# A change to a kernel

A Trainium2 kernel in raw Bass. Each change is traced through the code before it is run; then its result is given, and at the end why.

## The inputs

The reference program's inputs, by name, type and shape:

~~~text
x: float32 [2, 1024, 256]
cond_1024: float32 [2, 256]
L0_cond_Wx: float32 [256, 256]
L0_cond_Wh: float32 [256, 256]
L0_cond_b: float32 [256]
L0_ffn_shared_w1: float32 [1024, 256]
L0_ffn_shared_w2: float32 [256, 1024]
L0_ffn_experts_w1: float32 [8, 1024, 256]
L0_ffn_experts_w2: float32 [8, 256, 1024]
L0_ffn_gate_w: float32 [8, 256]
~~~

## The kernel

This version passes the check below. Parts that the changes do not touch are left out, as marked.

~~~python
from contextlib import ExitStack
import numpy as np
import concourse.bass as bass
from concourse import mybir
F32 = mybir.dt.float32
F16 = mybir.dt.float16
BF16 = mybir.dt.bfloat16
U32 = mybir.dt.uint32
ALU = mybir.AluOpType
ACT = mybir.ActivationFunctionType
AX = mybir.AxisListType
P = 128
B, T, D = 2, 1024, 256
HID = 1024
E = 8
SHARED = 0
TOP = 2
K = D // P
Q = HID // P
NTOK = B * T
C = P // B
L = T // C
COLS = C * B
# ... lines 24 to 27 left out
EXPECTED_SAME = P * K * (COLS - B)
TILES = NTOK // P
SLOT_TILES = (TOP * NTOK + E * (P - 1)) // P
COMMON_TILES = SLOT_TILES // 4 * 4 + 1
LOOPED = COMMON_TILES // 4 * 4 - 4
ALL_TILES = TILES + SLOT_TILES
META = 4
ROW = D + META
SORT_RING = 8
# ... lines 37 to 43 stand in the diff
MATRIX = WCOLS // 2
CHUNK = BANK
CHUNKS = WCOLS // CHUNK
WIDE = 2 * CHUNK
WIDES = WCOLS // WIDE
FFNS = E + 1
EXPONENT = 14
STATE_SCALE = float(2 ** EXPONENT)
LEAST_MAX = 2.0 ** -40
EXPONENT_MASK = 0x7F800000
SCALE_BITS = float((EXPONENT + 2 * 127) << 23)
UP_UNSCALE = 2.0 ** (-2 * EXPONENT)
HIDDEN_SCALE = 1.0 / D
DOWN_UNSCALE = D * 2.0 ** (-2 * EXPONENT)
# ... lines 58 to 75 stand in the diff
    with ctx:
        def sb(name, shape, dt=F32):
            return ctx.enter_context(nc.sbuf_tensor(name, shape, dt))
        def sem(name):
            return ctx.enter_context(nc.semaphore(name))
        sorted_rows = nc.dram_tensor("sorted_rows", [SLOT_TILES, P, ROW], F32).ap()
        sorted_slots = sorted_rows.rearrange("t p r -> (t p) r")
        w_slots = sb("w_slots", [P, FFNS * CHUNKS + 2, CHUNK])
        w_split = w_slots[:].rearrange("p s c -> p (s c)").bitcast(F16)
        chunk_bound = sb("chunk_bound", [P, FFNS, CHUNKS])
        chunk_bound_all = sb("chunk_bound_all", [P, FFNS, CHUNKS])
        bound = sb("bound", [P, FFNS, 2])
        w_pow = sb("w_pow", [P, FFNS, 2])
        w_scale = sb("w_scale", [P, FFNS, 2])
        ffn_scales = sb("ffn_scales", [P, 3, FFNS])
        tile_scales = sb("tile_scales", [P, ALL_TILES, 3])
        states = sb("states", [P, K, L + 1, COLS])
        space = sb("space", [P, SPACE])
        xT = space[:, 0:K * NTOK].rearrange("p (k n) -> p k n", k=K)
        xproj = space[:, K * NTOK:2 * K * NTOK].rearrange("p (k n) -> p k n", k=K)
        recurrence_w = sb("recurrence_w", [P, 2, K, D])
        wx_sb, wh_sb = recurrence_w[:, 0], recurrence_w[:, 1]
# ... lines 98 to 100 left out
        before = sb("before", [P, P])
# ... lines 102 to 113 left out
        at = [0]
        def carve(*shape):
            n = int(np.prod(shape))
            v = space[:, at[0]:at[0] + n]
            at[0] += n
            assert at[0] <= SPACE
# ... lines 120 to 126 left out
        after_rows = at[0]
        at[0] = RING * ROW
        onehot = carve(TOP, TILES, E)
        picked = carve(TILES, E)
        earlier = carve(E, TILES)
        per_tile = carve(E, TILES)
        running = carve(E, TILES)
        restart = carve(E, TILES)
        slot_of = carve(E, TILES)
        assert at[0] <= after_rows
        at[0] = after_rows
        ys = carve(RING, D)
        magnitudes = ys[:, 2:4].rearrange("p u d -> p (u d)").bitcast(BF16)
        hidden = carve(HID)
        hidden_rows = [v.bitcast(F16).rearrange("p (s n) -> p s n", s=2) for v in (
            recurrence_w[:].rearrange("p a k n -> p (a k n)"), carve(HID))]
        hiddenT = carve(2 * Q * P).bitcast(F16).rearrange("p (b s q n) -> p b s q n", b=2, s=2, q=Q)
        x_res = carve(2, D)
        slots_u = carve(TILES, TOP).bitcast(U32)
        meta = carve(TILES, META)
        sorted_meta = carve(SLOT_TILES, META)
        expert_of = carve(SLOT_TILES)
        chosen_here = carve(RING)
        expert_u = carve(SLOT_TILES).bitcast(U32)
# ... lines 151 to 154 left out
        n_drift = K * (COLS - B)
        drift = hidden[:, 0:n_drift].rearrange("p (k n) -> p k n", k=K)
        drift_ok = hidden[:, n_drift:2 * n_drift].rearrange("p (k n) -> p k n", k=K)
        routing_at = at[0]
        logits = carve(TILES, E)
        best_from = at[0]
# ... lines 161 to 165 left out
        masked = space[:, best_from:best_from + TOP * TILES * E].rearrange("p (t e) -> p t e", e=E)
        filled = logits.rearrange("p t e -> p (t e)").rearrange("p (e t) -> p e t", e=E)
        tiles_of = carve(E)
        tiles_upto = carve(E)
        base = carve(E)
        slots = carve(TOP, TILES)
        ended = carve(SLOT_TILES, E)
        is_expert = ended
        differs = space[:, routing_at:routing_at + SLOT_TILES - 1]
        scale_parts = space[:, routing_at:routing_at + SLOT_TILES * E].rearrange("p (t e) -> p t e", e=E)
        Z = [[ctx.enter_context(nc.psum_tensor(f"z{p}{m}", [P, BANK], F32)) for m in range(K)] for p in range(2)]
        PY = [ctx.enter_context(nc.psum_tensor(f"py{u}", [P, BANK], F32)) for u in range(2)]
        ahead = [Z[0], Z[1], PY]
        PX, PX1 = (ctx.enter_context(nc.psum_tensor(f"px{u}", [P, BANK], F32)) for u in range(2))
# ... lines 180 to 185 stand in the diff
        x_res_in = [sem(f"x_res_in{u}") for u in range(2)]
        xs_in = [sem(f"xs_in{u}") for u in range(RING)]
        consts = sem("consts")
        identity_ok, pad_ok = sem("identity_ok"), sem("pad_ok")
        xproj_mm, xproj_ok = sem("xproj_mm"), sem("xproj_ok")
        z_mm = [sem(f"z_mm{m}") for m in range(K)]
        h_ok = [sem(f"h_ok{k}") for k in range(K)]
        start_ok_general = sem("start_ok_general")
        z_mm_general = [sem(f"z_mm_general{m}") for m in range(K)]
        h_ok_general = [sem(f"h_ok_general{k}") for k in range(K)]
        drift_counted, drift_summed, drift_known = sem("drift_counted"), sem("drift_summed"), sem("drift_known")
        guess_ok = sem("guess_ok")
        x_hi_general, x_lo_general, up_mm_general, logits_general = (
            sem(n) for n in "x_hi_general x_lo_general up_mm_general logits_general".split())
        tiles_ok = sem("tiles_ok")
        logits_mm, gap_ok, tanh_ok, picked_ok, prefix_mm, prefix_read, routed = (
            sem(n) for n in "logits_mm gap_ok tanh_ok picked_ok prefix_mm prefix_read routed".split())
        chain = sem("chain")
        x_hi_ok, x_lo_ok, up_mm, hidden_ok, h_hi_ok, h_lo_ok, down_mm, y_ok = (
            sem(n) for n in "x_hi_ok x_lo_ok up_mm hidden_ok h_hi_ok h_lo_ok down_mm y_ok".split())
        turned = [[sem(f"turned_{part}{p}") for p in range(2)] for part in ("hi", "lo")]
        row_mm, row_hi, row_ok, row_copied = sem("row_mm"), sem("row_hi"), sem("row_ok"), sem("row_copied")
        sorted_ok = [sem(f"sorted_ok{u}") for u in range(SORT_RING)]
        meta_in, idx_ok, idx_step = sem("meta_in"), sem("idx_ok"), sem("idx_step")
        stored = [sem(f"stored{u}") for u in range(RING)]
        added = [sem(f"added{u}") for u in range(RING)]
        padded, padded_out = sem("padded"), sem("padded_out")
        pool_waited, sp_waited, act_waited = sem("pool_waited"), sem("sp_waited"), sem("act_waited")
        block = ctx.enter_context(nc.Block())
        GENERAL_ROUNDS = C - EXACT_ROUNDS
        def outs_of(t):
            return 16 * (t // RING) if t >= RING else None
        def column(k, j):
            return states[:, k, bass.ds(j, 1), :].rearrange("p a n -> p (a n)")
# ... lines 220 to 226 stand in the diff
            return w_slots[:, 2 * c + 2:2 * c + 4].rearrange("p s c -> p (s c)"), high, low, w_scale[:, f, m:m + 1]
        x_tiles = x_rows.rearrange("(t p) d -> t p d", p=P)
# ... lines 229 to 241 stand in the diff
            sp.dma_start(out[NTOK:NTOK + P, :], pad_row[:, 0:D]).then_inc(padded_out, 16)
            def tile_of(dram, t):
                return dram[bass.ds(t, 1), :, :].rearrange("a p d -> (a p) d")
            def turn(g, p):
                for part, ready in ((0, h_hi_ok), (1, h_lo_ok)):
                    sp.wait_ge(ready, g * HALVES + HALVES)
                    sp.sem_inc(sp_waited, 1)
                    if part == 0 and not (isinstance(g, int) and g < AHEAD):
                        sp.wait_ge(down_mm, g - 1)
                        sp.sem_inc(sp_waited, 1)
                    sp.dma_start_transpose(hiddenT[:, p, part], hidden_rows[p][:, part]).then_inc(turned[part][p], 16)
            sorted_x = sorted_rows.rearrange("t p r -> (t p) r").bitcast(F16).rearrange("(t p) r -> t p r", p=P)
            def load(t, u):
                sp.wait_ge(up_mm, (t + (TILES - RING + 1)) * HALVES)
                sp.sem_inc(sp_waited, 1)
                sp.dma_start_transpose(x16[:, u].rearrange("p a k n -> p (a k) n"),
                                       sorted_x[bass.ds(t, 1), :, 0:2 * D].rearrange("a p d -> (a p) d")).then_inc(xs_in[u], 16)
            def load_meta(start, tiles):
                sp.dma_start(sorted_meta[:, bass.ds(start, tiles)],
                             sorted_rows[bass.ds(start, tiles), :, D:D + META].rearrange("t p r -> p t r")).then_inc(meta_in, 16)
            for g in range(TILES):
                turn(g, g % 2)
                if g == TILES - 3:
                    for u in range(SORT_RING):
                        sp.wait_ge(sorted_ok[u], 16 * TOP * TILES // SORT_RING)
# ... lines 267 to 269 left out
                elif g > TILES - 3:
# ... lines 271 to 274 left out
            with sp.Fori(1, LOOPED // RING) as i:
                for u in range(RING):
                    turn(i * RING + (TILES + u), u % 2)
                    load(i * RING + (RING + u), u)
                    if u == 0:
                        sp.wait_ge(idx_ok, i + 1)
                        sp.sem_inc(sp_waited, 1)
                        load_meta(i * RING + RING, RING)
            for t in range(LOOPED, COMMON_TILES):
# ... lines 284 to 286 left out
                if t == LOOPED:
                    sp.wait_ge(idx_ok, LOOPED // RING + 1)
                    load_meta(LOOPED + RING, SLOT_TILES - LOOPED - RING)
            used = sp.value_load(used_u[0:1, 0:1], min_val=1, max_val=SLOT_TILES)
            with sp.If(used > COMMON_TILES):
                for t in range(COMMON_TILES, SLOT_TILES):
                    turn(TILES + t, t % 2)
            for t in range(COMMON_TILES, SLOT_TILES):
                sp.wait_ge(xs_in[t % RING], 16 * (t // RING + 1))
        @block.gpsimd
        def _(pool):
# ... lines 298 to 310 left out
                               allow_small_or_imprecise_dtypes=True).then_inc(consts, 1)
            nc.gpsimd.iota(iota_outs[:], pattern=[[16, SLOT_TILES // RING + 1], [0, RING]], base=0,
                           channel_multiplier=0, allow_small_or_imprecise_dtypes=True).then_inc(consts, 1)
            pool.wait_ge(pad_ok, 1)
            nc.gpsimd.iota(pad_row[:, D:D + 1], pattern=[[1, 1]], base=NTOK, channel_multiplier=1,
                           allow_small_or_imprecise_dtypes=True).then_inc(pad_ok, 2)
            def waited(semaphore, value):
                pool.wait_ge(semaphore, value)
# ... lines 319 to 327 stand in the diff
                                               P, bass.bass_isa.ReduceOp.max).then_inc(bound_all_ok, 1)
            for n in range(len(BOUND_BATCHES) - 1):
                reduce_bounds(n)
            reduce_bounds(len(BOUND_BATCHES) - 1)
            pool.wait_ge(routed, 1)
            pool.wait_ge(padded, 16)
            for t in range(TILES):
# ... lines 335 to 337 left out
                for k in range(TOP):
                    nc.gpsimd.indirect_dma_start(
                        out=sorted_slots, out_offset=bass.IndirectOffsetOnAxis(slots_u[:, t, k:k + 1], 0),
# ... lines 341 to 345 left out
            pool.wait_ge(tiles_ok, 1)
            used = pool.value_load(used_u[0:1, 0:1], min_val=1, max_val=SLOT_TILES)
            def add(t):
# ... lines 349 to 352 left out
                elif t:
# ... lines 354 to 358 left out
                nc.gpsimd.indirect_dma_start(
                    out=out, out_offset=bass.IndirectOffsetOnAxis(token_idx[:, t:t + 1], 0),
                    in_=ys[:, u], in_offset=None, compute_op=ALU.add).then_inc(added[u], 16)
            def all_added(end):
                for t in range(end - RING, end):
# ... lines 364 to 372 left out
                    add(t)
                all_added(SLOT_TILES)
        @block.vector
        def _(dve):
            links = [0]
            def link(instruction):
                links[0] += 1
# ... lines 380 to 386 stand in the diff
            nc.vector.tensor_scalar(guess[:, 0, :, 0:B], states[:, :, 0, 0:B], MAX_F16, -MAX_F16,
                                    ALU.min, ALU.max).then_inc(guess_ok, 1)
            def next_start(h, count, started):
# ... lines 390 to 398 stand in the diff
                dve.wait_ge(bound_all_ok, n + 1)
                flat = lambda v: v[:, start:end].rearrange("p f m -> p (f m)")
                link(nc.vector.tensor_reduce(flat(bound), chunk_bound_all[:, start:end].rearrange(
                    "p f (m s) -> p (f m) s", m=2), AX.X, ALU.max))
                link(nc.vector.tensor_scalar_max(flat(bound), flat(bound), LEAST_MAX))
                link(nc.vector.tensor_scalar(flat(w_pow).bitcast(U32), flat(bound).bitcast(U32),
                                             EXPONENT_MASK, None, ALU.bitwise_and))
                link(nc.vector.tensor_scalar(flat(w_scale).bitcast(U32), flat(w_pow).bitcast(U32),
                                             -1.0, SCALE_BITS, ALU.mult, ALU.add))
                nc.vector.tensor_scalar_mul(ffn_scales[:, 0, start:end], w_pow[:, start:end, 0], UP_UNSCALE)
                nc.vector.tensor_scalar_mul(ffn_scales[:, 1, start:end], w_scale[:, start:end, 0], HIDDEN_SCALE)
                link(nc.vector.scalar_tensor_tensor(ffn_scales[:, 2, start:end], w_pow[:, start:end, 0],
                                                    DOWN_UNSCALE, w_pow[:, start:end, 1], ALU.mult, ALU.mult))
            def split(c, high_by_act=False):
                whole, high, low, scale = wide(c)
                if c:
                    dve.wait_ge(split_ok, c)
                if high_by_act:
                    dve.wait_ge(high_ok, highs_by_act.index(c) + 1)
                else:
                    link(nc.vector.tensor_scalar(high, whole, scale, None, ALU.mult))
                nc.vector.scalar_tensor_tensor(low, whole, scale, high, ALU.mult, ALU.subtract).then_inc(split_ok, 1)
            def split_upto(end):
                for c in range(split_done[0], end):
# ... lines 423 to 435 stand in the diff
            def states_low(g, ready=x_hi_ok, done=x_lo_ok):
                dve.wait_ge(ready, g + 1)
                nc.vector.scalar_tensor_tensor(x16[:, g % RING, 1], states[:, :, g + 1], STATE_SCALE, x16[:, g % RING, 0],
                                               ALU.mult, ALU.subtract).then_inc(done, 1)
            for g in range(2):
                states_low(g)
            for k in range(K):
                dve.wait_ge(h_ok[k], SPECULATIVE_ROUNDS * L)
            link(nc.vector.tensor_sub(drift, states[:, :, L, 0:COLS - B], states[:, :, 0, B:COLS]))
# ... lines 445 to 451 left out
            with dve.If(same != EXPECTED_SAME):
                next_start(h_ok, SPECULATIVE_ROUNDS * L, start_ok_general)
                with dve.Fori(1, GENERAL_ROUNDS) as r:
                    next_start(h_ok_general, r * L, start_ok_general)
# ... lines 456 to 459 left out
            def hidden_low(g, p, n, h):
# ... lines 461 to 464 left out
                nc.vector.scalar_tensor_tensor(
                    hidden_rows[p][:, 1, half], hidden[:, half],
                    tile_scales[:, bass.ds(g, 1), 1:2].rearrange("p a n -> p (a n)"),
# ... lines 468 to 472 left out
            def shared_y(g):
# ... lines 474 to 478 left out
                nc.vector.scalar_tensor_tensor(ys[:, u], PY[u % 2][:, 0:D], tile_scales[:, g, 2:3], x_res[:, u % 2],
                                               ALU.mult, ALU.add).then_inc(y_ok, 1)
            def index(n, arrived, tiles=RING):
                def column(source, j):
                    return source[:, bass.ds(n * RING, tiles), j:j + 1].rearrange("p t a -> p (t a)")
                def here(source):
                    return source[:, bass.ds(n * RING, tiles)]
                gate = chosen_here[:, 0:tiles]
                dve.wait_ge(meta_in, arrived)
# ... lines 488 to 494 left out
                nc.vector.tensor_mul(here(y_scale), gate, tile_scales[:, bass.ds(n * RING + TILES, tiles), 2:3].rearrange(
                    "p t a -> p (t a)")).then_inc(idx_ok, 1)
            def route_gap():
                dve.wait_ge(logits_mm, 1)
                link(nc.vector.tensor_copy(logits, PX[:, 0:TILES * E].rearrange("p (t e) -> p t e", e=E)))
                for t in range(TILES):
                    last = nc.vector.max(best[:, t], logits[:, t])
                link(last)
                nc.vector.tensor_sub(gap, best[:, :, 1], best[:, :, 0]).then_inc(gap_ok, 1)
            def route_best():
                for t in range(TILES):
                    last = nc.vector.max_index(best_at[:, t], best[:, t], logits[:, t])
                link(last)
            def route_choice():
                for k in range(TOP):
                    last = nc.vector.tensor_copy(chosen[:, k], best_at[:, :, k])
                link(last)
                dve.wait_ge(consts, 6)
                for k in range(TOP):
                    last = nc.vector.tensor_tensor(
                        onehot[:, k], chosen[:, k].unsqueeze(2).broadcast_to([P, TILES, E]),
                        iota_e[:].unsqueeze(1).broadcast_to([P, TILES, E]), ALU.is_equal)
                link(last)
# ... lines 518 to 539 left out
            def route_rows():
# ... lines 541 to 547 left out
                for k in range(TOP):
                    last = nc.vector.tensor_mul(masked[:, k * TILES:(k + 1) * TILES], onehot[:, k], slot_of.rearrange("p e t -> p t e"))
                link(last)
                nc.vector.tensor_copy(hr[:, :, D:ROW], meta[:, 0:SORT_RING])
                link(nc.vector.tensor_reduce(slots.rearrange("p k t -> p (k t)"), masked, AX.X, ALU.add))
                for k in range(TOP):
                    last = nc.vector.tensor_copy(slots_u[:, :, k], slots[:, k])
                last.then_inc(routed, 1)
            def route_tiles():
                link(nc.vector.tensor_reduce(expert_of, ended, AX.X, ALU.add))
                link(nc.vector.tensor_tensor(differs, expert_of[:, 1:SLOT_TILES], expert_of[:, 0:SLOT_TILES - 1], ALU.not_equal))
                link(nc.vector.scalar_tensor_tensor(differs, expert_of[:, 1:SLOT_TILES], float(E), differs, ALU.is_ge, ALU.max))
                dve.wait_ge(consts, 7)
                nc.vector.scalar_tensor_tensor(neighbour_out[:, 1:SLOT_TILES], differs, 16.0, iota_outs[:, 0:SLOT_TILES - 1],
                                               ALU.mult, ALU.add)
                link(nc.vector.tensor_scalar_min(expert_of, expert_of, float(E - 1)))
                nc.vector.tensor_scalar_add(expert_u, expert_of, 1.0)
                link(nc.vector.tensor_tensor(is_expert, expert_of.unsqueeze(2).broadcast_to([P, SLOT_TILES, E]),
                                             iota_e[:].unsqueeze(1).broadcast_to([P, SLOT_TILES, E]), ALU.is_equal))
            def route_scales():
                for n in range(3):
                    link(nc.vector.tensor_mul(scale_parts, is_expert,
                                              ffn_scales[:, n, 1:FFNS].unsqueeze(1).broadcast_to([P, SLOT_TILES, E])))
                    last = nc.vector.tensor_reduce(tile_scales[:, TILES:ALL_TILES, n], scale_parts, AX.X, ALU.add)
                    if n < 2:
                        link(last)
                last.then_inc(tiles_ok, 1)
# ... lines 575 to 580 left out
            for g in range(1, TILES):
# ... lines 582 to 586 left out
                    states_low(g + AHEAD)
                if sorting:
                    row_low(row)
                hidden_low(g, g % 2, n, 1)
                if sorting:
                    row_low(row + 1)
                if g == 1:
                    route_gates()
# ... lines 595 to 613 stand in the diff
            for t in range(RING):
                expert(t, t, 16 * ((t + TILES) // 2))
                if t < AHEAD:
                    shared_y(t + TILES - AHEAD)
                if t % AHEAD == 0:
                    index(t // AHEAD, 16)
            with dve.Fori(1, LOOPED // RING) as i:
                for u in range(RING):
# ... lines 622 to 624 left out
            for t in range(LOOPED, COMMON_TILES):
                expert(t, t % RING, 16 * ((t + TILES) // 2))
                if t == LOOPED + AHEAD:
                    index(LOOPED // RING + 1, 16 * (LOOPED // RING + 1), SLOT_TILES - LOOPED - RING)
            used = dve.value_load(used_u[0:1, 0:1], min_val=1, max_val=SLOT_TILES)
            with dve.If(used > COMMON_TILES):
                for t in range(COMMON_TILES, SLOT_TILES):
                    expert(t, t % RING, 16 * ((t + TILES) // 2))
# ... lines 633 to 641 stand in the diff
            def next_start(m):
                return states[:, m, 0, B:COLS]
            def project_out(i, m):
# ... lines 645 to 656 stand in the diff
                            nc.scalar.activation(next_start(m), ahead[i % 3][m][:, u * COLS:(u + 1) * COLS - B], ACT.Tanh,
                                                 bias=bias_sb[:, m:m + 1]).then_inc(h_ok[m], 1)
# ... lines 659 to 669 stand in the diff
                        act.wait_ge(z[m], i * 2 + (r * L + u + 1))
                        if starts_next and u == 1:
                            nc.scalar.activation(next_start(m), Z[p][m][:, u * COLS:(u + 1) * COLS - B], ACT.Tanh).then_inc(h[m], 1)
                        else:
                            nc.scalar.activation(column(m, i * 2 + u + 1), Z[p][m][:, u * COLS:(u + 1) * COLS], ACT.Tanh).then_inc(h[m], 1)
                    if find_at is not None:
                        act.wait_ge(h[0], i * 2 + (r * L + u + 1))
                        find_bound(i * (2 * chunks) + (find_at + u * chunks), chunks)
            def shared_rows(g, done):
# ... lines 679 to 695 stand in the diff
            for k in range(K):
                act.wait_ge(h_ok[k], r * L + 2)
# ... lines 698 to 707 stand in the diff
                with act.Fori(0, GENERAL_ROUNDS) as r:
                    with act.Fori(0, L // 4) as j:
                        for p in range(2):
                            step_pair(z_mm_general, h_ok_general, r, j * 2 + p, p)
                for k in range(K):
                    act.wait_ge(h_ok_general[k], GENERAL_ROUNDS * L)
                for g in range(2):
                    shared_rows(g, x_hi_general)
                act.wait_ge(up_mm_general, 2 * HALVES)
            def tile_scale(g, n):
                return tile_scales[:, bass.ds(g, 1), n:n + 1].rearrange("p a n -> p (a n)")
# ... lines 719 to 737 left out
            def store(g):
                u = g % RING
                act.wait_ge(y_ok, g + 1)
                nc.scalar.dma_start(out_tiles[g], ys[:, u]).then_inc(stored[u], 16)
                if g + 2 < TILES:
                    nc.scalar.dma_start(x_res[:, u % 2], x_tiles[g + 2]).then_inc(x_res_in[u % 2], 16)
            def sorted_y(t, u, outs, indexed):
# ... lines 745 to 751 left out
                nc.scalar.mul(ys[:, u], PY[u % 2][:, 0:D], y_scale[:, bass.ds(t, 1)]).then_inc(y_ok, 1)
# ... lines 753 to 760 left out
            for g in range(1, TILES):
                row = 2 * (g - 1 - SORT_FROM)
                sorting = 0 <= row < TILES
                n = 16 * (g // 2) if g >= 2 else None
                hidden_half(g, g % 2, n, 0)
                if g + AHEAD < TILES:
                    shared_rows(g + AHEAD, x_hi_ok)
                elif g + 1 == TILES:
                    act.wait_ge(tiles_ok, 1)
                if sorting:
                    sort_row(row)
# ... lines 772 to 783 stand in the diff
                if g > AHEAD:
                    store(g - AHEAD - 1)
            def expert(t, u, n, outs, indexed):
                hidden_half(t + TILES, u % 2, n, 0)
                hidden_half(t + TILES, u % 2, n, 1)
                if isinstance(t, int) and t <= AHEAD:
                    store(TILES - AHEAD - 1 + t)
                if not (isinstance(t, int) and t < AHEAD):
# ... lines 792 to 796 left out
            with act.Fori(2, LOOPED // RING) as i:
# ... lines 798 to 812 left out
        def _(pe):
            pe.wait_ge(consts, 1)
            for _ in range(WARM_UP):
                nc.tensor.matmul(PX1[:, 0:P], ones[:], ones[:], start=True, stop=True)
            pe.wait_ge(wx_in, 16)
            def project(i, m):
                for n, (start, end) in enumerate(ARRIVALS):
                    if i == start:
                        pe.wait_ge(x_in[n], 16)
                if i >= 3:
                    pe.wait_ge(h_ok[m], 2 * (i - 2))
                for k in range(K):
                    last = nc.tensor.matmul(ahead[i % 3][m][:, 0:BLOCK], wx_sb[:, k, m * P:(m + 1) * P],
                                            xT[:, k, i * BLOCK:(i + 1) * BLOCK], start=k == 0, stop=k == K - 1)
                last.then_inc(xproj_mm, 1)
            def guess_step(i, u):
                if u == 0:
                    pe.wait_ge(xproj_ok, (i + 1) * K)
                if i or u:
                    for k in range(K):
                        pe.wait_ge(h_ok[k], i * 2 + u)
                for k in range(K):
                    for m in range(K):
                        last = nc.tensor.matmul(ahead[i % 3][m][:, u * COLS:(u + 1) * COLS], wh_guess[:, k, m * P:(m + 1) * P],
# ... lines 837 to 850 stand in the diff
            pe.wait_ge(xproj_ok, K * BLOCKS)
            def inject(p, i, m):
                nc.tensor.matmul(Z[p][m][:, 0:BLOCK], identity[:], xproj[:, m, bass.ds(i * BLOCK, BLOCK)],
                                 start=True, stop=True)
            def inject_first():
                for m in range(K):
                    inject(0, 0, m)
            def router(start, end):
                for t in range(start, end):
                    for k in range(K):
                        last = nc.tensor.matmul(PX[:, t * E:(t + 1) * E], states[:, k, t + 1], gate_sb[:, k],
                                                start=k == 0, stop=k == K - 1)
                return last
            def up_half(u, f, h, done):
                for k in range(K):
                    for x_part, part in ((0, 0), (0, 1), (1, 0)):
                        last = nc.tensor.matmul(Z[u % 2][h][:], x16[:, u, x_part, k], weight(f, k * HID + h * BANK, BANK, part),
                                                start=k == 0 and x_part == 0 and part == 0,
                                                stop=k == K - 1 and x_part == 1)
                last.then_inc(done, 1)
            def pair(z, h, r, i, p, first=False, final=False, route=False):
                chained = isinstance(r, int) or not first
                for u in range(2):
                    for k in range(K):
                        if k == 0 and (chained or u):
                            pe.wait_ge(h[0], i * 2 + (r * L + u))
                        for m in range(K):
                            if k + m == 1 and (chained or u) and (m == 1) == (u == 1):
                                pe.wait_ge(h[1], i * 2 + (r * L + u))
                            last = nc.tensor.matmul(Z[p][m][:, u * COLS:(u + 1) * COLS], wh_sb[:, k, m * P:(m + 1) * P],
                                                    column(k, i * 2 + u), start=False, stop=k == K - 1, skip_group_check=True)
                            if k == K - 1:
                                last.then_inc(z[m], 1)
# ... lines 884 to 887 left out
            def round_(z, h, r):
                for i in range(2):
                    pair(z, h, r, i, i, first=i == 0)
                with pe.Fori(1, L // 4 - 1) as j:
                    for p in range(2):
                        pair(z, h, r, j * 2 + p, p)
                for i in range(L // 2 - 2, L // 2):
                    pair(z, h, r, i, i % 2, final=i == L // 2 - 1)
            for r in range(1, SPECULATIVE_ROUNDS - 1):
                inject_first()
                round_(z_mm, h_ok, r)
            pe.wait_ge(gate_in, 16)
            inject_first()
            for i in range(L // 2):
                pair(z_mm, h_ok, SPECULATIVE_ROUNDS - 1, i, i % 2, first=i == 0, final=i == L // 2 - 1, route=True)
            for k in range(K):
                pe.wait_ge(h_ok[k], SPECULATIVE_ROUNDS * L)
            router(TILES - 1, TILES).then_inc(logits_mm, 1)
            pe.wait_ge(split_ok, WIDES)
# ... lines 907 to 919 left out
            with pe.If(same != EXPECTED_SAME):
                pe.wait_ge(up_mm, 2 * HALVES)
                with pe.Fori(0, GENERAL_ROUNDS) as r:
# ... lines 923 to 925 left out
                for k in range(K):
                    pe.wait_ge(h_ok_general[k], GENERAL_ROUNDS * L)
# ... lines 928 to 933 left out
            def up(g, u, f, arrived=None):
                if arrived is None:
                    pe.wait_ge(x_hi_ok, g + 1)
                    pe.wait_ge(x_lo_ok, g + 1)
                else:
                    pe.wait_ge(xs_in[u], arrived)
# ... lines 940 to 943 left out
            def prefix_sums():
                pe.wait_ge(picked_ok, 1)
                for n, m in enumerate((before, ones)):
                    last = nc.tensor.matmul(PX[:, (n + 1) * P:(n + 2) * P], m[:], picked.rearrange("p t e -> p (t e)"),
                                            start=True, stop=True)
                last.then_inc(prefix_mm, 1)
            def down(g, p, n, f):
                if not (isinstance(g, int) and g < 2):
                    pe.wait_ge(y_ok, g - 1)
                for low in range(2):
# ... lines 954 to 956 left out
                    for q in range(Q):
                        for part in range(1 if low else 2):
                            last = nc.tensor.matmul(PY[p][:, 0:D], hiddenT[:, p, low, q], weight(f, MATRIX + q * D, D, part),
                                                    start=q == 0 and not low and part == 0,
                                                    stop=q == Q - 1 and low == 1)
                last.then_inc(down_mm, 1)
            def rows(t):
                if t >= 2:
                    pe.wait_ge(row_ok, t - 1)
                for k in range(K):
                    last = nc.tensor.transpose(row_bank[t % 2][:, k * P:(k + 1) * P], states[:, k, t + 1], identity[:])
                last.then_inc(row_mm, 1)
            def expert(t):
                return pe.value_load(expert_u[0:1, bass.ds(t, 1)], min_val=1, max_val=E)
            for g in range(TILES):
# ... lines 972 to 976 left out
                if g + AHEAD == TILES:
                    pe.wait_ge(split_ok, FFNS * WIDES)
                    pe.wait_ge(tiles_ok, 1)
# ... lines 980 to 986 left out
            def iteration(t, u, n, arrived, up_next=True):
                if up_next:
                    up(TILES + t + AHEAD, (u + AHEAD) % RING, expert(t + AHEAD), arrived)
                down(TILES + t, u % 2, n, expert(t))
            with pe.Fori(0, LOOPED // RING) as i:
# ... lines 992 to 1002 left out
def kernel(**inputs):
# ... lines 1004 to 1007 left out
    a = {n: _np.asarray(v) for n, v in inputs.items()}
    x = a["x"].reshape(B, C, L, D)
# ... lines 1010 to 1013 left out
    laid = {
        "x_cols": x.transpose(3, 2, 1, 0).reshape(K, P, NTOK),
        "x_rows": x.transpose(2, 1, 0, 3).reshape(NTOK, D),
        "h0_cols": a["cond_1024"].reshape(B, K, P).transpose(2, 1, 0),
        "wx": a["L0_cond_Wx"].reshape(K, P, D).transpose(1, 0, 2),
        "wh": a["L0_cond_Wh"].reshape(K, P, D).transpose(1, 0, 2),
        "bias": a["L0_cond_b"].reshape(K, P).T,
        "weights": _np.concatenate([w1, w2], axis=2),
# ... lines 1022 to 1025 left out
    for name, v in laid.items():
# ... lines 1027 to 1033 left out
    return got.reshape(L, C, B, D).transpose(2, 1, 0, 3).reshape(B, T, D)
~~~

## The check

Each version is built for the chip and then run in the instruction-level simulator with its race detector on. The run must end, and the outputs must be finite and agree with the reference within bounds. A version can fail by a data race, a semaphore race, a deadlock, NaN or inf, wrong values, a read of memory that it has not written, or a refusal by the build. The simulator fills memory that was never written with NaN and refuses most reads of bytes that still belong to an earlier tile.

## Change 1, to the kernel above

~~~diff
--- before.py
+++ after.py
@@ -37,7 +37,7 @@
 BANK = 512
 BLOCK = 2 * COLS
 BLOCKS = NTOK // BLOCK
-ARRIVALS = ((0, 1), (1, 2), (2, 4), (4, BLOCKS))
+ARRIVALS = ((0, 1), (1, 2), (2, 4), (4, 6), (6, BLOCKS))
 HALVES = HID // BANK
 TPB = BANK // P
 WCOLS = K * HID + Q * D
@@ -58,18 +58,19 @@
 RING = 4
 SPACE = 2 * K * NTOK + 2 * HID - 512
 AHEAD = 2
-WARM_UP = 14
+WARM_UP = 6
 SORT_FROM = 2
 SORT_TILES = TILES // 2
-EARLY_WIDES = 6 * WIDES - 2
-BOUND_BATCHES = ((0, 2), (2, 3), (3, 4), (4, 5), (5, 6), (6, FFNS))
-FOUND_BY_DVE = BOUND_BATCHES[0][1]
-WIDE_FINDS_FROM = FOUND_BY_DVE + L // CHUNKS
-SPLIT_FROM = 6
-LATE_WIDES = BOUND_BATCHES[-1][0] * WIDES
-LATE_SPLITS = tuple(range(LATE_WIDES + (3 * n + 1) // 2, LATE_WIDES + (3 * n + 4) // 2) for n in range(TILES - 2 - SPLIT_FROM))
+EARLY_WIDES = 22
+BOUND_BATCHES = ((0, 1), (1, 2), (2, 3), (3, 4), (4, 5), (5, 6), (6, FFNS))
+FOUND_BY_DVE = 2 * CHUNKS - 2
+WIDE_FINDS_FROM = FOUND_BY_DVE + L
+LATE_FINDS_FROM = WIDE_FINDS_FROM + 2 * L
+LATE_FINDS = (FFNS * CHUNKS - LATE_FINDS_FROM) // 2
+SPLITS_AT = {3: (22, 23), 5: (24,), 6: (25, 26), 7: (27,), 8: (28, 29), 9: (30,), 10: (31,), 11: (32, 33), 12: (34,), 13: (35,)}
+HIGHS_FROM = 6
 def found_upto(f):
-    return (min(f, WIDE_FINDS_FROM) - FOUND_BY_DVE) * CHUNKS + max(f - WIDE_FINDS_FROM, 0) * WIDES
+    return min(f * CHUNKS, WIDE_FINDS_FROM) - FOUND_BY_DVE + max(f * CHUNKS - WIDE_FINDS_FROM, 0) // 2
 LAST = FFNS - 1
 def build(nc, x_cols, x_rows, h0_cols, wx, wh, bias, weights, gate_cols, out):
     ctx = ExitStack()
@@ -180,6 +181,7 @@
         row_bank = [PX, PX1]
         wx_in, wh_in, x_in = sem("wx_in"), sem("wh_in"), [sem(f"x_in{n}") for n in range(len(ARRIVALS))]
         bias_in, h0_in, gate_in = sem("bias_in"), sem("h0_in"), sem("gate_in")
+        w_up_in = sem("w_up_in")
         w_in = [sem(f"w_in{f}") for f in range(FFNS)]
         bound_ok, found = sem("bound_ok"), sem("found")
         bound_all_ok, split_ok, high_ok = sem("bound_all_ok"), sem("split_ok"), sem("high_ok")
@@ -220,7 +222,7 @@
         def weight(f, at, n, part):
             c, start = divmod(at, WIDE)
             return w_split[:, bass.ds(f * (2 * WCOLS) + (2 * c + part) * WIDE + start, n)]
-        highs_by_act = [late[0] for late in LATE_SPLITS]
+        highs_by_act = [late[0] for g, late in SPLITS_AT.items() if g >= HIGHS_FROM]
         def wide(c):
             f, m = c // WIDES, c % WIDES // (WIDES // 2)
             high, low = (w_split[:, (2 * c + part) * WIDE:(2 * c + part + 1) * WIDE] for part in range(2))
@@ -229,13 +231,24 @@
         out_tiles = out.rearrange("(t p) d -> t p d", p=P)
         @block.sync
         def _(sp):
-            for n, (start, end) in enumerate(ARRIVALS):
+            def load_x(n):
+                start, end = ARRIVALS[n]
                 columns = slice(start * BLOCK, end * BLOCK)
                 sp.dma_start(xT[:, :, columns], x_cols[:, :, columns].rearrange("k p n -> p k n")).then_inc(x_in[n], 16)
+            def load_weights(f, start, end, arrived):
+                sp.dma_start(w_slots[:, f * CHUNKS + 2 + start:f * CHUNKS + 2 + end].rearrange("p s c -> p (s c)"),
+                             weights[f, :, start * CHUNK:end * CHUNK]).then_inc(arrived, 16)
+            load_x(0)
+            sp.dma_start(wh_sb, wh).then_inc(wh_in, 16)
+            load_x(1)
+            load_x(2)
+            load_weights(0, 0, CHUNKS // 2, w_up_in)
+            load_x(3)
+            load_weights(0, CHUNKS // 2, CHUNKS, w_in[0])
+            load_x(4)
             sp.dma_start(gate_sb[:], gate_cols).then_inc(gate_in, 16)
-            for f in range(FFNS):
-                sp.dma_start(w_slots[:, f * CHUNKS + 2:(f + 1) * CHUNKS + 2].rearrange("p s c -> p (s c)"),
-                             weights[f]).then_inc(w_in[f], 16)
+            for f in range(1, FFNS):
+                load_weights(f, 0, CHUNKS, w_in[f])
             sp.wait_ge(pad_ok, 3)
             sp.dma_start(sorted_rows.rearrange("t p r -> p t r"),
                          pad_row[:].unsqueeze(1).broadcast_to([P, SLOT_TILES, ROW])).then_inc(padded, 16)
@@ -319,9 +332,9 @@
                 pool.sem_inc(pool_waited, 1)
             def reduce_bounds(n):
                 start, end = BOUND_BATCHES[n]
-                if n == 0:
-                    pool.wait_ge(bound_ok, 2)
-                else:
+                if n < 2:
+                    pool.wait_ge(bound_ok, n + 2)
+                if n > 0:
                     pool.wait_ge(found, found_upto(end))
                 nc.gpsimd.partition_all_reduce(chunk_bound_all[:, start:end].rearrange("p f c -> p (f c)"),
                                                chunk_bound[:, start:end].rearrange("p f c -> p (f c)"),
@@ -380,7 +393,7 @@
                 instruction.then_inc(chain, 1)
                 dve.wait_ge(chain, links[0])
             nc.vector.memset(guess[:, 0, :, B:COLS], 0.0).then_inc(guess_ok, 1)
-            nc.vector.memset(chunk_bound[:, WIDE_FINDS_FROM:], 0.0).then_inc(bound_ok, 1)
+            nc.vector.memset(chunk_bound[:].rearrange("p f c -> p (f c)")[:, WIDE_FINDS_FROM:], 0.0).then_inc(bound_ok, 1)
             dve.wait_ge(wh_in, 16)
             nc.vector.tensor_scalar(wh_guess, wh_sb, MAX_F16, -MAX_F16, ALU.min, ALU.max).then_inc(guess_ok, 1)
             dve.wait_ge(h0_in, 16)
@@ -390,9 +403,9 @@
                 for k in range(K):
                     dve.wait_ge(h[k], count)
                 nc.vector.tensor_copy(states[:, :, 0, B:COLS], states[:, :, L, 0:COLS - B]).then_inc(started, 1)
-            def find_largest(f):
-                dve.wait_ge(w_in[f], 16)
-                return nc.vector.tensor_reduce(chunk_bound[:, f], w_slots[:, f * CHUNKS + 2:(f + 1) * CHUNKS + 2],
+            def find_largest(f, start, end, arrived):
+                dve.wait_ge(arrived, 16)
+                return nc.vector.tensor_reduce(chunk_bound[:, f, start:end], w_slots[:, f * CHUNKS + 2 + start:f * CHUNKS + 2 + end],
                                                AX.X, ALU.max, apply_absolute_value=True)
             def find_scales(n):
                 start, end = BOUND_BATCHES[n]
@@ -423,13 +436,14 @@
                     split(c)
                 split_done[0] = end
             split_done = [0]
-            for f in range(FOUND_BY_DVE):
-                last = find_largest(f)
-            last.then_inc(bound_ok, 1)
+            find_largest(0, 0, CHUNKS // 2, w_up_in)
+            find_largest(0, CHUNKS // 2, CHUNKS, w_in[0]).then_inc(bound_ok, 1)
             find_scales(0)
             link(nc.vector.tensor_copy(tile_scales[:, 0:TILES].rearrange("p t s -> p s t"),
                                        ffn_scales[:, :, 0:1].broadcast_to([P, 3, TILES])))
-            split_upto(FOUND_BY_DVE * WIDES)
+            split_upto(1)
+            find_largest(1, 0, FOUND_BY_DVE - CHUNKS, w_in[1]).then_inc(bound_ok, 1)
+            split_upto(WIDES)
             for n in range(1, len(BOUND_BATCHES) - 1):
                 find_scales(n)
                 split_upto(min(BOUND_BATCHES[n][1] * WIDES, EARLY_WIDES))
@@ -595,19 +609,15 @@
                     route_slots()
                 elif g == 2:
                     route_rows()
-                elif g < TILES - 2:
-                    if g == 3:
-                        split_upto(LATE_WIDES)
-                    elif g == 4:
-                        find_scales(5)
-                        route_tiles()
-                    elif g == 5:
-                        route_scales()
+                elif g == 4:
+                    route_tiles()
+                elif g == LATE_FINDS:
+                    find_scales(len(BOUND_BATCHES) - 1)
+                    route_scales()
                 if g >= AHEAD:
                     shared_y(g - AHEAD)
-                if SPLIT_FROM <= g < TILES - 2:
-                    for c in LATE_SPLITS[g - SPLIT_FROM]:
-                        split(c, high_by_act=c in highs_by_act)
+                for c in SPLITS_AT.get(g, ()):
+                    split(c, high_by_act=c in highs_by_act)
             def expert(t, u, n):
                 hidden_low(t + TILES, u % 2, n, 0)
                 hidden_low(t + TILES, u % 2, n, 1)
@@ -633,9 +643,8 @@
         @block.scalar
         def _(act):
             nc.scalar.dma_start(wx_sb, wx).then_inc(wx_in, 16)
+            nc.scalar.dma_start(states[:, :, 0, 0:B], h0_cols).then_inc(h0_in, 16)
             nc.scalar.dma_start(bias_sb[:], bias).then_inc(bias_in, 16)
-            nc.scalar.dma_start(wh_sb, wh).then_inc(wh_in, 16)
-            nc.scalar.dma_start(states[:, :, 0, 0:B], h0_cols).then_inc(h0_in, 16)
             act.wait_ge(guess_ok, 1)
             nc.scalar.activation(space[:, SPACE - 1:SPACE], guess[:, 0, 0, B:B + 1], ACT.Silu)
             act.wait_ge(bias_in, 16)
@@ -645,12 +654,10 @@
                 act.wait_ge(xproj_mm, i * K + m + 1)
                 nc.scalar.activation(xproj[:, m, i * BLOCK:(i + 1) * BLOCK], ahead[i % 3][m][:, 0:BLOCK], ACT.Identity,
                                      bias=bias_sb[:, m:m + 1]).then_inc(xproj_ok, 1)
-            for m in range(K):
-                project_out(0, m)
+            for n in range(K + 1):
+                project_out(n // K, n % K)
             for i in range(BLOCKS):
                 for u in range(2):
-                    if i + 1 < BLOCKS:
-                        project_out(i + 1, u)
                     for m in range(K):
                         act.wait_ge(z_mm[m], i * 2 + (u + 1))
                         if i * 2 + u + 1 == L:
@@ -659,11 +666,17 @@
                         else:
                             nc.scalar.activation(guess[:, 1 - u, m], ahead[i % 3][m][:, u * COLS:(u + 1) * COLS], ACT.Tanh,
                                                  bias=bias_sb[:, m:m + 1]).then_inc(h_ok[m], 1)
+                    n = i * K + u + K + 1
+                    if n < BLOCKS * K:
+                        project_out(n // K, n % K)
             def find_bound(c, n):
-                nc.scalar.activation(magnitudes[:, 0:n * CHUNK], w_slots[:, bass.ds(c + 2, n), :].rearrange("p a c -> p (a c)"), ACT.Abs,
-                                     accum_out=chunk_bound[:].rearrange("p f c -> p (f c)")[:, bass.ds(c, 1)]).then_inc(found, 1)
+                if c % CHUNKS == 0 or c == FOUND_BY_DVE:
+                    act.wait_ge(w_in[c // CHUNKS], 16)
+                nc.scalar.activation(magnitudes[:, 0:n * CHUNK], w_slots[:, c + 2:c + 2 + n, :].rearrange("p a c -> p (a c)"), ACT.Abs,
+                                     accum_out=chunk_bound[:].rearrange("p f c -> p (f c)")[:, c:c + 1]).then_inc(found, 1)
             def find_last(c):
-                find_bound(LAST * CHUNKS + 2 * c, 2)
+                act.wait_ge(found, 2 * L + c)
+                find_bound(LATE_FINDS_FROM + 2 * c, 2)
             def step_pair(z, h, r, i, p, find_at=None, chunks=1, starts_next=False):
                 for u in range(2):
                     for m in range(K):
@@ -679,17 +692,9 @@
                 nc.scalar.mul(x16[:, g % RING, 0], states[:, :, g + 1], STATE_SCALE).then_inc(done, 1)
             for r in range(1, SPECULATIVE_ROUNDS):
                 chunks = 1 if r == 1 else 2
-                first_found = FOUND_BY_DVE if r == 1 else WIDE_FINDS_FROM
-                find_at = first_found * CHUNKS
-                steps = CHUNKS // chunks // 2
+                find_at = FOUND_BY_DVE if r == 1 else WIDE_FINDS_FROM
                 act.wait_ge(bound_ok, 1)
-                act.wait_ge(w_in[first_found], 16)
-                with act.Fori(0, steps // 2) as j:
-                    for p in range(2):
-                        step_pair(z_mm, h_ok, r, j * 2 + p, p, find_at, chunks)
-                for i in range(steps, L // 2 - 1):
-                    if i % steps == 0:
-                        act.wait_ge(w_in[first_found + i // steps], 16)
+                for i in range(L // 2 - 1):
                     step_pair(z_mm, h_ok, r, i, i % 2, find_at, chunks)
                 if r < SPECULATIVE_ROUNDS - 1:
                     step_pair(z_mm, h_ok, r, L // 2 - 1, 1, find_at, chunks, starts_next=True)
@@ -698,10 +703,7 @@
             for g in range(2):
                 shared_rows(g, x_hi_ok)
             step_pair(z_mm, h_ok, r, L // 2 - 1, 1, find_at, chunks)
-            act.wait_ge(w_in[LAST], 16)
-            for c in range(WIDES // 2):
-                act.wait_ge(found, found_upto(LAST) + c)
-                find_last(c)
+            find_last(0)
             act.wait_ge(drift_known, 1)
             same = act.value_load(same_count_u[0:1, 0:1], min_val=0, max_val=EXPECTED_SAME)
             with act.If(same != EXPECTED_SAME):
@@ -772,12 +774,12 @@
                 hidden_half(g, g % 2, n, 1)
                 if sorting:
                     sort_row(row + 1)
-                if g <= WIDES // 2:
-                    c = WIDES // 2 + g - 1
-                    act.wait_ge(found, found_upto(LAST) + c)
-                    find_last(c)
-                if SPLIT_FROM <= g < TILES - 2:
-                    c = highs_by_act[g - SPLIT_FROM]
+                if g < LATE_FINDS:
+                    find_last(g)
+                if g >= HIGHS_FROM and g in SPLITS_AT:
+                    if g == HIGHS_FROM:
+                        act.wait_ge(tiles_ok, 1)
+                    c = SPLITS_AT[g][0]
                     whole, high, low, scale = wide(c)
                     act.wait_ge(split_ok, c)
                     nc.scalar.mul(high, whole, scale).then_inc(high_ok, 1)
@@ -837,14 +839,14 @@
                                                 guess[:, u, k], start=False, stop=k == K - 1, skip_group_check=True)
                         if k == K - 1:
                             last.then_inc(z_mm[m], 1)
-            for m in range(K):
-                project(0, m)
+            for n in range(2 * K):
+                project(n // K, n % K)
             pe.wait_ge(guess_ok, 3)
             for i in range(BLOCKS):
                 for u in range(2):
-                    if i + 1 < BLOCKS:
-                        project(i + 1, u)
                     guess_step(i, u)
+                    if i + 2 < BLOCKS:
+                        project(i + 2, u)
             pe.wait_ge(identity_ok, 3)
             pe.wait_ge(wh_in, 16)
             pe.wait_ge(h0_in, 16)
~~~

### Trace

1. The hunks in order.
 - ARRIVALS goes to five pieces, so there are five `x_in` semaphores.
 - The constants change: WARM_UP, EARLY_WIDES, seven BOUND_BATCHES, FOUND_BY_DVE in chunks, LATE_FINDS, SPLITS_AT, `found_upto`.
 - `w_up_in` is new, and `highs_by_act` comes from SPLITS_AT.
 - SP: x, wh and weight loads are interleaved, and expert 0's weights arrive in two halves.
 - Pool: `reduce_bounds` waits change (`bound_ok`, `found`).
 - DVE: the `chunk_bound` memset is flat; `find_largest` takes a range; the start-up splits, the per-tile routing branches and the late splits move.
 - ACT: h0 loads earlier and wh leaves this queue; the `project_out` order changes; `find_bound` has static indices and its own `w_in` waits; `find_last` runs at 0 and at g = 1..4 and writes `magnitudes`; highs start at g = 6.
 - PE: `project` runs two blocks ahead over the `ahead` banks.

2. Numbers. K=2, L=16, BLOCKS=8, TILES=16, WCOLS=4096, CHUNKS=8, WIDES=4, FFNS=9, so there are 72 chunks. FOUND_BY_DVE=14, WIDE_FINDS_FROM=30, LATE_FINDS_FROM=62, LATE_FINDS=5.

3. Do the finds cover every chunk? DVE covers 0..7, then `find_largest(1, 0, 6, ...)` covers 8..13. Round 1 of ACT uses c = 2i+14+u, giving 14..29. The two-chunk round uses c = 4i+30+2u, giving 30..60 in even steps. `find_last` gives 62, 64, 66, 68, 70. That is 16+16+5 = 37 finds. `found_upto` gives 2 for end=2, 10, 17, 21, 25, and 37 for end=9. Each value equals the finds needed. The odd slots from 31 up stay at the memset's zero, and wide finds start even, so none crosses an expert.

4. Are weights present before each find? `if c % CHUNKS == 0 or c == FOUND_BY_DVE` waits for w_in[1] at 14, w_in[2] at 16, w_in[3] at 24, w_in[4..7] at 32..56 and w_in[8] at 64. Chunk 30 belongs to expert 3, already awaited at 24. For expert 0, DVE waits on `w_up_in` and then on `w_in[0]`. Both halves have their own semaphore, so no count is shared.

5. `bound_ok` increments are memset 1, second half of expert 0 2, and expert 1's part 3. Pool waits for 2 at n=0 and 3 at n=1, plus found 2. All three increments come from DVE, so batch 1 sees chunks 8..15 complete.

6. Does a split overwrite a chunk not yet bounded? Split c reads slots 2c+2 and 2c+3 and writes slots 2c and 2c+1, which hold chunks 2c-2 and 2c-1. `split_upto(1)` writes slots 0 and 1 only. Batches 1..5 reach min(24, 22) = 22. SPLITS_AT then lists 22..35 without a gap. Split 24 is the first of expert 6; it runs at g=5 after `find_scales(len(BOUND_BATCHES) - 1)`. The order holds.

7. ACT highs: 25, 27, 28, 30, 31, 32, 34, 35 at g = 6..13. ACT waits `tiles_ok` at g=6, so w_scale is ready, and waits `split_ok` c before each write. DVE's `high_ok` index matches. DVE raises `tiles_ok` at g=5 after Pool gets found 37, and ACT supplies that at g=4. No cycle.

8. PE and ACT start-up. PE projects blocks 0 and 1, then after guess_step(i,u) projects (i+2,u). For block 3 the wait `h_ok[m]` ≥ 2 covers the last tanh read of block 0 in `ahead[0][m]`. ACT does n = 0, 1, 2 and then n = 2i+u+3. guess_step(1,0) needs xproj_ok 4, met by n=3 after ACT's (0,0). n=4 needs xproj_mm 5, from project(2,0) issued after guess_step(0,0). A middle trip, i=4, projects block 6 after `h_ok` 8. At (6,0) n=15 is last, giving the 16 that guess_step(7,0) needs. The arrival waits at i = 0, 1, 2, 4, 6 all occur.

9. `magnitudes` is the next question, since `find_last` now runs later. It is `ys[:, 2:4]` viewed as BF16, i.e. 512 fp32 or 1024 bf16 columns. A two-chunk find writes all 1024, which means both ys[:,2] and ys[:,3]. The removed code stopped at `g <= WIDES // 2`, which is g=2; the new code is `if g < LATE_FINDS: find_last(g)`, hence g = 3 and 4 too.

10. Who else writes those bytes? DVE runs `if g >= AHEAD: shared_y(g - AHEAD)`, so at g=4 shared_y(2) writes `ys[:, u]` with u=2. Is find_last(3) ordered before it? DVE's hidden_low(4, ..., 1) needs ACT's hidden_half(4, ..., 1), which follows find_last(3) in ACT's strict FIFO. It is.

11. Is find_last(4) ordered with shared_y(2)? ACT at g=4 issues hidden_half(4,0), shared_rows, sort_row(2), hidden_half(4,1), sort_row(3), then find_last(4). DVE at g=4 consumes hidden_half(4,1) and sort_row(3), runs route_tiles, then shared_y(2). Everything DVE needs from ACT stands in front of the find. DVE learns of `found` 37 only through `bound_all_ok` in find_scales(6), under `elif g == LATE_FINDS`, which is g=5. That is one tile too late. It covers shared_y(3), not shared_y(2).

12. Does the reverse order exist? find_last(4) waits `found` ≥ 36, ACT's own counter. `store(g - AHEAD - 1)` comes after it at g=4 and is store(1), waiting y_ok 2; store(2) is at g=5. No printed wait puts the find after y_ok 3. PE's down(2) needs only tile 2's hidden rows and turns, produced earlier. The omitted lines at the head of shared_y hold its waits; they are unchanged and served code whose finds ended at g=2, so nothing printed suggests a `found` wait there.

13. Consequence: the ACT Abs output and DVE's ys[:,2] are two writes with no semaphore between them. The independent engines page of the Trainium skill (the big picture) says engines run in parallel and are ordered only by semaphores. If the find lands second, bf16 magnitudes replace tile 2's output rows before store(2) reads them; the detector should report the overlap first.

14. The loads, counts, splits and bank rotation close. The one open access is ACT's find_last(4) against DVE's shared_y(2) on ys slot 2, present on every schedule as an unordered pair. Wrong values would only be a later symptom. The forecast is a data race.

Verdict before the run: it fails with a data race (chance of passing: 14 in 100).

### Result

The version failed with a data race.

~~~text
RaceCondition: Single-core race (core 0)
WRITE(space) without proper synchronization with prior op WRITE(space) which is Activation instruction #189, but this WRITE is only synchronized with Activation instructions through #188.
Prior Instruction I-2830 : ACT Activation wait:S[found]>=36 out=[dt.bfloat16@space_set+5184:[[19456, 128], [1, 1024]], dt.float32@chunk_bound_set+70:[[72, 128], [1, 1]]] in=[dt.float32@w_slots_set+36864:[[37888, 128], [1, 1024]], 0, 1, 0] func=ActivationFunctionType.Abs  update:S[found]++1
Current Instruction I-1807 : DVE TensorScalarPtr wait:S[down_mm]>=3 out=[dt.float32@space_set+2592:[[9728, 128], [1, 256]]] in=[dt.float32@py0_set:[[512, 128], [1, 256]], dt.float32@tile_scales_set+8:[[165, 128], [1, 1]], dt.float32@space_set+7200:[[9728, 128], [1, 256]]] op0=AluOpType.mult reverse0=False op1=AluOpType.add reverse1=False apply_transpose=False is_tensor_scalar_addr=False is_scalar_tensor_tensor=True is_tensor_tensor_scan=False negate_second_output=False  update:S[y_ok]++1
~~~

## Trying a fix

Step 11 found this fault. The prior write, Activation #189 waiting `found` >= 36, is `find_last(4)` on `magnitudes`; the current one, waiting `down_mm` >= 3, is `shared_y(2)`. DVE must wait for `found` 37 before that call, one tile before `find_scales` supplies it.

~~~diff
--- before.py
+++ after.py
@@ -616,4 +616,6 @@
                     route_scales()
                 if g >= AHEAD:
+                    if g + 1 == LATE_FINDS:
+                        dve.wait_ge(found, found_upto(FFNS))
                     shared_y(g - AHEAD)
                 for c in SPLITS_AT.get(g, ()):
~~~

`found_upto(FFNS)` is 37, the total number of finds, so the wait covers `find_last(4)` and no later increment exists. DVE has by then consumed ACT's `hidden_half(4, ...)` and `sort_row(3)`, and the find needs only `found` 36, so no cycle appears. `shared_y(3)` follows `find_scales` already. The remaining risk is a second fault in the moved splits or routing that this race hid. Chance of passing: 85 in 100.

The patched version passed the check.

The pass bears out the cause, in the simulator alone; the patched version was not run on a chip. The wait cures the fault and gives up the overlap of `shared_y(2)` with `find_last(4)`. "DVE must wait for `found` 37" is too strong: separate scratch would also do, if there is room for it. That DVE has consumed ACT's `hidden_half` and `sort_row` rests on left-out lines, but the message agrees: DVE is synchronized through Activation #188, and the find is #189.

## Why change 1 failed

The deciding rule stands in the Trainium skill's architecture overview: engines run in parallel, and only semaphores order them. Before the change `find_scales(5)` also ran at g=4 in front of `shared_y(2)`, which gave that write a second cover. A chip is exposed too: if the find writes last, magnitudes replace tile 2's result before `store(2)`. How often that happens was not measured.

The trace in hindsight. The forecast before the run was right, and by the real cause; steps 9 to 12 decided it. The message settles step 12's doubt about the omitted head of `shared_y`: no wait there covers the find.

The counts recomputed hold: 37 finds, `found_upto` 2, 10, 17, 21, 25, 37, the eight highs, and xproj_ok 16. Step 1 lists EARLY_WIDES among the constants that change, but only its text does: `6 * WIDES - 2` was 22 already. One word is too strong: step 12 says that down(2) "needs only tile 2's hidden rows and turns", but the printed `down` also waits for y_ok 1. That wait does not order the find, so the conclusion stands.

Steps 10 and 11 rest partly on the left-out waits in `hidden_low` and `row_low`. Step 12 rightly credits the older code's safety to finds ending at g=2: by step 10's argument the later hidden halves already ordered them before `shared_y(2)`. Step 11 names only the `found` path; `hidden_low` for tile 5 would likely order DVE after the find too, but also only at g=5.

To carry over. When a change issues scratch-writing instructions later, or delays the wait that covers them, list every buffer the scratch aliases and check that each access to those bytes on another engine is still ordered by waits, directly or through a chain of them, on the right side of every scratch write.
